# A change to a kernel

A Trainium2 kernel in raw Bass. Each change is traced through the code before it is run; then its result is given, and at the end why.

## The inputs

From the reference program:

~~~python
kernel_name = 'mk_conv_attn_hybrid_d4_conv_nhwc768_r4_2fae20'
~~~

The reference program's inputs, by name, type and shape:

~~~text
x: float32 [4, 16, 16, 192]
L0_conv_in_proj_w: float32 [192, 192]
L0_conv_conv_w: float32 [96, 1, 3, 3]
L0_conv_conv_b: float32 [96]
L0_conv_x_proj_w: float32 [4, 44, 96]
L0_conv_dt_projs_w: float32 [4, 96, 12]
L0_conv_dt_projs_b: float32 [4, 96]
L0_conv_A_logs: float32 [384, 16]
L0_conv_Ds: float32 [384]
L0_conv_out_norm_g: float32 [96]
L0_conv_out_norm_b: float32 [96]
L0_conv_out_proj_w: float32 [192, 96]
L1_conv_w_qkv: float32 [192, 576]
L1_conv_w_out: float32 [192, 192]
L2_attn_w_qkv: float32 [576, 192]
L2_attn_b_qkv: float32 [576]
L2_attn_w_proj: float32 [192, 192]
L2_attn_b_proj: float32 [192]
L2_attn_w_fc1: float32 [768, 192]
L2_attn_b_fc1: float32 [768]
L2_attn_w_fc2: float32 [192, 768]
L2_attn_b_fc2: float32 [192]
L2_attn_g1: float32 [192]
L2_attn_beta1: float32 [192]
L2_attn_g2: float32 [192]
L2_attn_beta2: float32 [192]
L2_attn_scales: float32 [13]
L2_ffn_gate_w: float32 [16, 192]
L2_ffn_w1: float32 [16, 512, 192]
L2_ffn_w2: float32 [16, 192, 512]
L2_ffn_w3: float32 [16, 512, 192]
L2_ffn_sw1: float32 [1024, 192]
L2_ffn_sw2: float32 [192, 1024]
L2_ffn_sw3: float32 [1024, 192]
L3_attn_w_qkv: float32 [192, 576]
L3_attn_b_qkv: float32 [576]
L3_attn_w_out: float32 [192, 192]
L3_attn_b_out: float32 [192]
L3_ffn_Wr: float32 [8, 192]
L3_ffn_Wi: float32 [8, 768, 192]
L3_ffn_bi: float32 [8, 768]
L3_ffn_Wo: float32 [8, 192, 768]
L3_ffn_bo: float32 [8, 192]
~~~

## The kernel

This version passes the check below. Parts that the changes do not touch are left out, as marked.

~~~python
import concourse.bass as bass
from concourse import mybir
from contextlib import ExitStack
import math
F32 = mybir.dt.float32
BF16 = mybir.dt.bfloat16
F16 = mybir.dt.float16
I16 = mybir.dt.int16
I8 = mybir.dt.int8
I32 = mybir.dt.int32
U32 = mybir.dt.uint32
ALU = mybir.AluOpType
ACT = mybir.ActivationFunctionType
AX = mybir.AxisListType
ds = bass.ds
NB = 4
HW = 16
L = HW * HW
T = NB * L
C = 192
P = 128
CH = C // 2
NT = T // P
# ... lines 24 to 31 left out
    def ps(self, name, shape, dt=F32):
# ... lines 33 to 72 left out
        self.rs = sb("gn_rs", [CH, self.N])
    def vector(self, v, src, dst, ps, ready, order=range(2 * NB)):
# ... lines 75 to 99 left out
    def tensor(self, pe, group, ps, ready=None):
# ... lines 101 to 117 left out
        self.rs = ctx.sb("ln_rs", [P, NT])
# ... lines 119 to 178 left out
        ps = ctx.ps("ps_l1", [P, 8, BANK])
# ... lines 180 to 203 left out
        turned, stats, var, std, rstd, normed, back, gate, res_ps, res = (
            S("turned"), S("stats"), S("var"), S("std"), S("rstd"), S("normed"), S("back"), S("gate"), S("res_ps"), S("res"))
# ... lines 206 to 223 left out
        before = inner.sb("before_f", [P, P])
# ... lines 225 to 280 left out
                v.tensor_copy(const["before"][:, :], before[:, :]).then_inc(constants, 1)
# ... lines 282 to 350 left out
        rs = ctx.sb("l1_rs", [P, NT])
# ... lines 352 to 646 left out
                def add(n):
                    m = n % STEPS
                    if n < N - 1:
                        pe.wait_ge(weighted, n + 1)
                    for half in range(NHALF):
                        if n == N - 1:
                            pe.wait_ge(weighted_last, half + 1)
                        mm = pe.matmul(ps[0:DI, 6 + half, :], selT[:, n % NG, :], hC[:, n % 3, half * BANK:(half + 1) * BANK],
                                       start=(n == STEPS), stop=(m == STEPS - 1))
                        if half or n == N - 1:
                            mm.then_inc(y_added, 1)
# ... lines 658 to 688 left out
QT = L // P
KN = 11 * HW
# ... lines 691 to 693 left out
def neighbour_layer(nc, K, X, D):
    with ExitStack() as stack:
# ... lines 696 to 701 left out
        wo = ctx.sb("n_wo", [P, 3, C])
# ... lines 703 to 710 left out
        nm = ctx.sb("n_nm", [P, 2, QT, NH])
        nmT = ctx.sb("n_nmT", [P, 2, L], F16)
        PT = ctx.sb("n_PT", [P, 3, 2 * KN])
# ... lines 714 to 718 left out
        OT = ctx.sb("n_OT", [P, 2, NG3, L])
        gn = GroupNorm(ctx, "l2")
        ps = ctx.ps("ps_l2", [P, 8, BANK])
        S = lambda n: ctx.sem(f"l2_{n}")
        loaded, masked, x_turned, x_sb, cleared = S("loaded"), S("masked"), S("x_turned"), S("x_sb"), S("cleared")
        proj, high, split, v_proj, v_sb = S("proj"), S("high"), S("split"), S("v_proj"), S("v_sb")
        picked, picked_act, picked_vec = S("picked"), S("picked_act"), S("picked_vec")
        scores, peak, nm_turned, nm_sb, scored, expd, summed = (
            S("scores"), S("peak"), S("nm_turned"), S("nm_sb"), S("scored"), S("expd"), S("summed"))
        sums_turned, widened = S("sums_turned"), S("widened")
        o_sb, bc, inverse, normed, o_proj, added = S("o_sb"), S("bc"), S("inverse"), S("normed"), S("o_proj"), S("added")
# ... lines 730 to 739 left out
        with nc.Block() as block:
# ... lines 741 to 764 left out
            def _(v):
                gn.vector(v, xT, xn, ps[0:CH, 7, :], lambda e, i: e.wait_ge(x_sb, 2 * NHALF))
                def low(i):
                    half, o = i // 4, ORDER[i % 4]
                    at = slice(half * BANK, (half + 1) * BANK)
                    v.wait_ge(high, i + 1)
                    v.scalar_tensor_tensor(lo[:, o, at], ps[0:CH, i if i < 4 else 2 + i % 2, :], QS if o < 2 else 1.0, hi[:, o, at],
                                           ALU.mult, ALU.subtract).then_inc(split, 1)
# ... lines 773 to 778 left out
                def top(n):
                    b, h = divmod(n, NH)
                    v.wait_ge(scores, n + 1)
                    v.tensor_reduce(nm[:, b % 2, :, h], ps[:, n % 2, 0:QT * KN].rearrange("p (q k) -> p q k", q=QT), AX.X, ALU.max,
                                    negate=True).then_inc(peak, 1)
# ... lines 784 to 793 left out
                def normalise(n):
                    b, g = divmod(n, NG3)
                    v.wait_ge(bc, n + 1)
                    if b >= 2:
                        v.wait_ge(o_proj, b - 1)
                    v.tensor_tensor(OT[:, b % 2, g, :], OTr[:, n % 2, :], ps[:, 7, 0:L], ALU.mult).then_inc(normed, 1)
                def add(b):
                    v.wait_ge(o_proj, b + 1)
                    v.tensor_tensor(X[:, 2 * b:2 * b + 2, :], X[:, 2 * b:2 * b + 2, :],
                                    ps[:, 4, 0:2 * C].rearrange("p (t c) -> p t c", t=2), ALU.add).then_inc(added, 1)
# ... lines 804 to 842 left out
            def _(act):
# ... lines 844 to 858 left out
                def exponentials(n):
                    act.wait_ge(scored, n + 1)
                    if n >= 3:
                        act.wait_ge(p_low, n - 2)
                    act.activation(PT[:, n % 3, :], ps[:, 2 + n % 2, 0:2 * KN], ACT.Exp, bias=lift[:, :]).then_inc(expd, 1)
                    if n % 2 == 0:
                        act.wait_ge(expd, n + 1)
                        if n >= 3:
                            act.wait_ge(summed, n - 2)
                        act.activation(Ph[:, n % 3, :], PT[:, n % 3, :], ACT.Copy).then_inc(p_act, 1)
                def take_output(n):
                    act.wait_ge(summed, HG * (n + 1))
                    if n >= 2:
                        act.wait_ge(normed, n - 1)
                    act.activation(OTr[:, n % 2, :], ps[:, 5 + n % 2, 0:L], ACT.Copy).then_inc(o_sb, 1)
# ... lines 874 to 904 left out
            def _(pe):
# ... lines 906 to 936 left out
                def score(n):
                    b, h = divmod(n, NH)
                    if h % 2 == 0 and b % 2 == 0:
                        u = UNITS * (b // 2) + 3 * (h // 2) + 2
                        pe.wait_ge(picked_act, u // 2 + 1)
                        pe.wait_ge(picked_vec, (u + 1) // 2)
                    if n < 2:
                        pe.wait_ge(v_sb, n + 1)
                        pe.wait_ge(masked, 32)
                    else:
                        pe.wait_ge(peak, n - 1)
                    for q in range(QT):
                        mm = pe.matmul(ps[:, n % 2, q * KN:(q + 1) * KN], Q[:, h, b * L + q * P:b * L + (q + 1) * P],
                                       Kp[:, h // 2, qspan(b, q)], start=True, stop=True)
                    mm.then_inc(scores, 1)
# ... lines 952 to 973 left out
                def output(n):
                    b, h = divmod(n, NH)
                    n4, s = divmod(n, HG)
                    bank = ps[:, 5 + n4 % 2, 0:L]
                    if s == 0:
                        if n4 >= 2:
                            pe.wait_ge(o_sb, n4 - 1)
                        elif n4 == 0:
                            pe.wait_ge(cleared, 5)
                        pe.matmul(bank, K["zero"][:, 0:P], K["zero"][:, 0:L], start=True, stop=False)
                    pe.wait_ge(p_low, n + 1)
                    for k in range(QT):
                        at = VPAD + ((2 * b + k) * NH + h) * P - 32 * s
                        out, span = bank[:, k * (L - KN):k * (L - KN) + KN], slice(k * KN, (k + 1) * KN)
                        pe.matmul(out, Vh[:, at:at + P], Ph[:, n % 3, span], start=False, stop=False)
                        pe.matmul(out, Vh[:, at:at + P], Pl[:, n % 3, span], start=False, stop=False)
                        mm = pe.matmul(out, Vl[:, at:at + P], Ph[:, n % 3, span], start=False, stop=(s == HG - 1 and k == QT - 1))
                    mm.then_inc(summed, 1)
# ... lines 992 to 1003 left out
                def project_out(b):
                    pe.wait_ge(normed, NG3 * (b + 1))
                    pe.wait_ge(added, b)
                    pe.wait_ge(nm_sb, min(b + 2, NB))
                    for t in range(2):
                        for g in range(NG3):
                            mm = pe.matmul(ps[:, 4, t * C:(t + 1) * C], OT[:, b % 2, g, t * P:(t + 1) * P], wo[:, g, :],
                                           start=(g == 0), stop=(g == NG3 - 1))
                    mm.then_inc(o_proj, 1)
# ... lines 1013 to 1050 left out
FT = FF // P
# ... lines 1052 to 1056 left out
def quantised_layer(nc, K, X, D):
    with ExitStack() as stack:
# ... lines 1059 to 1073 left out
        rs = ctx.sb("q_rs", [P, 2, NT])
        qh = ctx.sb("q_qh", [P, 4, BANK], I8)
        qk = ctx.sb("q_qk", [P, 6 * T], BF16)
# ... lines 1077 to 1081 left out
        nm = ctx.sb("q_nm", [P, 4, QT, 2])
# ... lines 1083 to 1087 left out
        sums = ctx.sb("q_sums", [P, NH, QT])
# ... lines 1089 to 1091 left out
        PT = ctx.sb("q_PT", [P, 2, QT, L], BF16)
        Os = ctx.sb("q_Os", [P, NT, C])
        OT = ctx.sb("q_OT", [CH, 2, T])
# ... lines 1095 to 1107 left out
        ps = ctx.ps("ps_l3", [P, 8, BANK])
        S = lambda n: ctx.sem(f"l3_{n}")
        loaded, vec, constants, scaled, stats, var, std, normed, turned_n, centred, n_ready = (
# ... lines 1111 to 1117 left out
        scores, shifted, negmax, offset, diff, quot, rest, expo, square, expd, factor = (
            S("scores"), S("shifted"), S("negmax"), S("offset"), S("diff"), S("quot"), S("rest"),
            S("expo"), S("square"), S("expd"), S("factor"))
        prob, turned, turned_sb, summed, o_sb = S("prob"), S("turned"), S("turned_sb"), S("summed"), S("o_sb")
# ... lines 1122 to 1142 left out
        with nc.Block() as block:
# ... lines 1144 to 1189 left out
            def _(v):
# ... lines 1191 to 1246 left out
                    step(v.tensor_scalar(nm[:, i, :, 1], K["ident"][:, 0:QT], 0.0, k(K_CLAMP), ALU.mult, ALU.subtract))
                v.tensor_scalar(XI[:, :], K["ident"][:, :], k(K_XC), -1.0, ALU.mult, ALU.mult).then_inc(constants, 1)
# ... lines 1249 to 1260 left out
                def normalise(g):
                    lo, hi = LN2[g]
                    v.wait_ge(std, g + 3)
                    step(v.reciprocal(rs[:, 0, lo:hi], sd[:, lo:hi]))
                    for t in range(lo, hi):
                        v.tensor_scalar(N[:, t, :], U[:, t, :], mv[:, t, 0:1], rs[:, 0, t:t + 1], ALU.subtract, ALU.mult).then_inc(normed, 1)
# ... lines 1267 to 1295 left out
                def maximum(h):
                    v.wait_ge(shifted, h + 1)
                    v.tensor_reduce(nm[:, h % 4, :, 0], lt[:, h % LT, :, :], AX.X, ALU.max, negate=True).then_inc(negmax, 1)
                def from_clamp(h):
# ... lines 1300 to 1302 left out
                    v.tensor_reduce(off[:, h % 4, :], nm[:, h % 4, :, :], AX.X, ALU.add).then_inc(offset, 1)
                def take_turned(g):
                    v.wait_ge(turned, g + 1)
                    if g >= 2:
                        v.wait_ge(summed, g - 1)
                    v.tensor_scalar(PT[:, g % 2, :, :], ps[:, 2 + g % 2, 0:L].bitcast(F16).rearrange("p (k q) -> p k q", k=QT),
                                    -CENTRE / 128, None, ALU.add).then_inc(turned_sb, 1)
                def exponential(e, q):
# ... lines 1311 to 1317 left out
                    v.scalar_tensor_tensor(ex[:, e % NH, q, :], ps[:, 5 + e % 2, q * L:(q + 1) * L], k(K_CI), e2[:, e % 4, q, :].bitcast(BF16),
                                           ALU.add, ALU.mult, accum_out=sums[:, e % NH, q:q + 1]).then_inc(expd, 1)
                group = lambda a, j: a[:, :, :].rearrange("p h q -> p (h q)")[:, (j % 2) * GROUP * QT:(j % 2 + 1) * GROUP * QT]
                def reciprocals(j):
                    v.wait_ge(expd, (j + 1) * GROUP * QT)
# ... lines 1323 to 1326 left out
                    v.reciprocal(ratios, group(sums, j)).then_inc(ratio, 1)
# ... lines 1328 to 1342 left out
                for n in range(STEPS):
# ... lines 1344 to 1373 left out
                    if n == 15:
# ... lines 1375 to 1377 left out
                        v.reciprocal(k(K_PER), k(K_FC2)).then_inc(prepared, 1)
# ... lines 1379 to 1448 left out
            def _(act):
# ... lines 1450 to 1453 left out
                for n in range(2 * NHALF):
                    half, c = divmod(n, 2)
                    act.wait_ge(turned_n, n + 1)
                    act.activation(nh[:, c, half * BANK:(half + 1) * BANK], ps[0:CH, 4 + n, :], ACT.Identity, scale=cols[:, c, 0:1],
                                   bias=cols[:, c, 1:2]).then_inc(centred, 1)
                def evacuate(n):
# ... lines 1460 to 1463 left out
                    act.activation(qh[:, n % 4, :], ps[:, home(n), :], ACT.Identity, scale=kf[:, K_QKV:K_QKV + 1],
                                   bias=bqk[:, o:o + 1]).then_inc(evac, 1)
# ... lines 1466 to 1468 left out
                def shift(h):
                    act.wait_ge(scores, h + 1)
# ... lines 1471 to 1474 left out
                def above_clamp(h):
# ... lines 1476 to 1478 left out
                    for q in range(QT):
                        act.activation(xi[:, h % 3, q, :], lt[:, h % LT, q, :], ACT.Relu, bias=off[:, h % 4, q:q + 1]).then_inc(diff, 1)
                def weigh(p):
                    act.wait_ge(factor, p // GROUP + 1)
                    if p >= 2:
                        act.wait_ge(turned, p - 1)
                    act.activation(pi[:, p % 2, 1, :], ex[:, p % NH, 1, :], ACT.Identity, scale=fac[:, p % NH, 1:2],
                                   bias=kf[:, K_FLOOR:K_FLOOR + 1]).then_inc(prob_act, 1)
                def squares(g):
                    act.wait_ge(rest, g + 1)
                    act.activation(ps[:, 5 + g % 2, :], ps[:, 5 + g % 2, :], ACT.Square,
                                   bias=kf[:, K_SQUARE:K_SQUARE + 1]).then_inc(square, 1)
# ... lines 1491 to 1493 left out
                def copy_turned(b):
                    act.wait_ge(o_turned, b + 1)
                    act.activation(OT[:, :, b * L:(b + 1) * L], ps[0:CH, 7, :].rearrange("p (c t) -> p c t", c=2), ACT.Copy).then_inc(oT_sb, 1)
# ... lines 1497 to 1509 left out
                def recentre(n):
                    half, c = divmod(n - 4, 2)
                    act.wait_ge(turned_n, n + 1)
                    act.activation(nf[:, c, half * BANK:(half + 1) * BANK], ps[0:CH, (5, 2)[half] + c, :], ACT.Identity, scale=cols[:, c, 2:3],
                                   bias=cols[:, c, 3:4]).then_inc(centred, 1)
# ... lines 1515 to 1546 left out
                for n in range(FF2):
# ... lines 1548 to 1550 left out
                    act.activation(hf[:, n % 4, :], ps[:, RING[n % 4], :], ACT.Gelu, scale=kf[:, K_FC1:K_FC1 + 1],
                                   bias=b1[:, n % FT:n % FT + 1]).then_inc(gelu, 1)
# ... lines 1553 to 1555 left out
                for p in range(NB):
                    act.wait_ge(down, p + 1)
                    act.activation(p8[:, p, :], ps[:, (4, 7, 2, 3)[p], 0:QT * C], ACT.Identity, scale=kf[:, K_FC2:K_FC2 + 1],
                                   bias=kf[:, K_ZERO:K_ZERO + 1]).then_inc(down_read, 1)
# ... lines 1560 to 1563 left out
            def _(pe):
                pe.wait_ge(K["q"]["quantised"], 20)
                keep_busy(pe, K, ps[:, 0, :], 18)
                for half in range(NHALF):
                    for t in range(4 * half, 4 * half + 4):
                        pe.wait_ge(normed, t + 1)
# ... lines 1570 to 1602 left out
                def score(h):
                    b, group = h // NH, h % NH // HG
                    if h < 2:
                        pe.wait_ge(evac, 6)
                    else:
                        pe.wait_ge(shifted, h - 1)
                    if h % (2 * NH) == 0:
                        pe.wait_ge(qk_ready, 6 * (h // (2 * NH) + 1))
                    at = slice(32 * (h % HG), 32 * (h % HG) + HE)
                    for q in range(QT):
                        mm = pe.matmul(ps[:, h % 2, q * L:(q + 1) * L],
                                       qk[at, group * T + b * L + q * P:group * T + b * L + (q + 1) * P],
                                       qk[at, (3 + group) * T + b * L:(3 + group) * T + (b + 1) * L], start=True, stop=True)
                    mm.then_inc(scores, 1)
                def turn(g):
                    pe.wait_ge(prob, by_pool(g + 1))
                    if g % 2:
                        pe.wait_ge(prob_act, by_act(g + 1))
                    if g < 2:
                        pe.wait_ge(v_ready, g + 1)
                    else:
                        pe.wait_ge(turned_sb, g - 1)
                    for kt in range(QT):
                        for q in range(QT):
                            mm = pe.transpose(ps[:, 2 + g % 2, 0:L].bitcast(F16)[:, kt * L + q * P:kt * L + (q + 1) * P],
                                              pi[:, g % 2, q, kt * P:(kt + 1) * P], K["identh"][:, :])
                    mm.then_inc(turned, 1)
                def remainder(r):
                    pe.wait_ge(quot, r + 1)
                    if r >= 2:
                        pe.wait_ge(expd, (r - 1) * QT)
                    pe.matmul(ps[:, 5 + r % 2, :], K["identh"][:, :], xi[:, r % 3, :, :].rearrange("p q k -> p (q k)"), start=True, stop=False)
                    pe.matmul(ps[:, 5 + r % 2, :], XI[:, :], qi[:, r % 3, :], start=False, stop=True).then_inc(rest, 1)
                def weighted(e):
                    b, h = divmod(e, NH)
                    pe.wait_ge(turned_sb, e + 1)
# ... lines 1639 to 1663 left out
                def turn_norm(lo, hi):
                    if lo == 0:
                        pe.wait_ge(expd, HEADS * QT)
                    else:
                        pe.wait_ge(turned_sb, HEADS)
                    for t in range(lo, hi):
                        half = t // 4
                        pe.wait_ge(normed, NT + t + 1)
# ... lines 1672 to 1746 left out
class Turned:
    def __init__(self, ctx):
        self.turned, self.copied = ctx.sem("uT_turned"), ctx.sem("uT_copied")
    def tensor(self, pe, use, ln, ln_use, U, ps, ident):
        for n in range(4):
# ... lines 1752 to 1755 left out
            mm.then_inc(self.turned, 1)
    def scalar(self, act, use, uT, ps):
        for n in range(4):
            act.wait_ge(self.turned, 4 * use + n + 1)
# ... lines 1760 to 1777 left out
def expert_layer(nc, K, X, D, ln, pre, use, routed, tiles, gated, R, out=None):
# ... lines 1779 to 1808 left out
    with ExitStack() as stack:
# ... lines 1810 to 1852 left out
        bias = ctx.sb(f"{pre}_bias", [P, 4, tiles])
# ... lines 1854 to 1863 left out
        ps = ctx.ps(f"ps_{pre}", [P, 8, BANK])
# ... lines 1865 to 1879 left out
        turned, turned_sb, up, activated, h_full, h_high, h_done, down, taken, added = (
# ... lines 1881 to 1890 left out
        with nc.Block() as block:
            @block.sync
            def _(sync):
                def load(w):
# ... lines 1895 to 1910 left out
                    if not gated:
                        if w >= 4:
                            sync.wait_ge(activated, tiles * (w - 3))
                        sync.dma_start(bias[:, w % 4, :], D[f"{pre}_b"][rows(P), :]).then_inc(b_in[w % 4], 16)
                def load_rows(n):
# ... lines 1916 to 1918 left out
                    if n >= DIRECT + M_X:
                        sync.wait_ge(turned, n - M_X + 1)
# ... lines 1921 to 1958 left out
            def _(pool):
                def high(k):
                    b, q = divmod(k, PAIRS)
                    if gated:
                        pool.wait_ge(h_full, k + 1)
                    else:
                        pool.wait_ge(activated, 2 * k + 2)
                    if b >= 2 and q == 0:
                        pool.wait_ge(down, b - 1)
                    src = h32[:, k % 3, :] if gated else act_out[:, k % 3, :]
                    pool.tensor_copy(h_hi[:, b % 2, q, :], src).then_inc(h_high, 1)
# ... lines 1970 to 2001 left out
            def _(v):
# ... lines 2003 to 2032 left out
                def low(k):
                    b, q = divmod(k, PAIRS)
                    if k < EARLY:
                        v.wait_ge(early_high, k + 1)
                    else:
                        v.wait_ge(h_high, k + 1 - EARLY)
                    src = h32[:, k % 3, :] if gated else act_out[:, k % 3, :]
                    v.tensor_tensor(h_lo[:, b % 2, q, :], src, h_hi[:, b % 2, q, :], ALU.subtract).then_inc(h_done, 1)
# ... lines 2041 to 2098 left out
                def one_hot(n):
                    if n >= 2:
                        v.wait_ge(turned, n - 1)
# ... lines 2102 to 2172 left out
            def _(act):
# ... lines 2174 to 2199 left out
                if gated:
                    act.wait_ge(route, 2)
                    act.activation(lg[:], lg[:], ACT.Exp, scale=UNIT).then_inc(route_act, 1)
                else:
                    act.wait_ge(route, 6)
                    act.activation(wts[:, :, 1], wts[:, :, 1], ACT.Exp).then_inc(route_act, 1)
                def turn_rows(b):
                    n = plan[b].arg
                    act.wait_ge(turned, n + 1)
                    if b >= 2:
                        act.wait_ge(up, PAIRS * (b - 1))
                    if n < DIRECT:
                        act.activation(xt[n % 2][:, 0:2, :].rearrange("p a t -> p (a t)"), ps[:, 4, :], ACT.Copy)
                        act.activation(xt[n % 2][:, 2, :], ps[:, 5, 0:BS], ACT.Copy).then_inc(turned_sb, 1)
                        return
                    act.activation(xt[n % 2][:, :, :].rearrange("p a t -> p (a t)"), half_bank(4 + n % 2), ACT.Copy).then_inc(turned_sb, 1)
# ... lines 2216 to 2224 left out
                for b in range(STEPS):
# ... lines 2226 to 2228 left out
                    for q in range(PAIRS):
# ... lines 2230 to 2235 left out
                        else:
                            act.wait_ge(b_in[w % 4], 16 * (w // 4 + 1))
                            for i in range(2):
                                act.activation(act_out[:, k % 3, i * BS:(i + 1) * BS], ps[:, k % 4, i * BS:(i + 1) * BS], ACT.Gelu, scale=UNIT,
                                               bias=bias[:, w % 4, 2 * q + i:2 * q + i + 1]).then_inc(activated, 1)
# ... lines 2241 to 2258 left out
            def _(pe):
# ... lines 2260 to 2280 left out
                def turn(b):
                    n = plan[b].arg
                    if n < DIRECT:
                        pe.wait_ge(hot_ready, NT * (n + 1))
                        pe.wait_ge(turned_sb, n)
                        for part in range(PARTS_X):
                            out = ps[:, 4 + part // 2, (part % 2) * BS:(part % 2 + 1) * BS]
                            for t in range(NT):
                                mm = pe.matmul(out, U16[:, 0, t, part * P:(part + 1) * P], hot[:, n % 2, t, :], start=(t == 0), stop=(t == NT - 1))
                        mm.then_inc(turned, 1)
                        return
                    pe.wait_ge(x_in[n % M_X], 16 * ((n - DIRECT) // M_X + 1))
                    if n == DIRECT:
                        pe.wait_ge(turned_sb, n)
                    elif n >= 2:
                        pe.wait_ge(turned_sb, n - 1)
                    for part in range(PARTS_X):
                        for i in range(2):
                            mm = pe.transpose(half_bank(4 + n % 2)[:, part * BS + i * P:part * BS + (i + 1) * P],
                                              xg[n % M_X][:, i, part * P:(part + 1) * P], K["identh"][:, :])
                    mm.then_inc(turned, 1)
                def up_block(b):
# ... lines 2303 to 2306 left out
                    if plan[b].kind == "routed":
                        pe.wait_ge(turned_sb, plan[b].arg + 1)
# ... lines 2309 to 2371 left out
                if not gated:
                    pe.wait_ge(picked, 2)
                    pe.wait_ge(activated, 2 * STEPS * PAIRS)
                    pe.wait_ge(turned_sb, ROUTED)
# ... lines 2376 to 2396 left out
class LastWeights:
# ... lines 2398 to 2406 left out
        self.bias = ctx.sb("gw_bias", [P, GE, GT])
# ... lines 2408 to 2427 left out
    def high(self, act, n):
        w, i = divmod(n, 3)
        src, hi, lo = self.parts(n)
        act.wait_ge(self.w_in[w], 64)
        if w >= 5:
            act.wait_ge(self.lo_done, 3 * (9 - w) + 3)
        act.activation(hi, src, ACT.Copy, scale=WS).then_inc(self.hi_done, 1)
    def low(self, v, n):
        src, hi, lo = self.parts(n)
        v.wait_ge(self.hi_done, n + 1)
        v.scalar_tensor_tensor(lo, src, WS, hi, ALU.mult, ALU.subtract).then_inc(self.lo_done, 1)
def last_layer(nc, K, X, D, ln, use, R, out):
# ... lines 2440 to 2442 left out
    with ExitStack() as stack:
# ... lines 2444 to 2490 left out
        ps = ctx.ps("ps_g", [P, 8, BANK])
# ... lines 2492 to 2504 left out
        turned, turned_sb, up, activated, h_high, h_done, down, taken = (
# ... lines 2506 to 2509 left out
        with nc.Block() as block:
            @block.sync
            def _(sync):
                def load_rows(b):
# ... lines 2514 to 2516 left out
                    if b >= G_DIRECT + G_X:
                        sync.wait_ge(turned, b - G_X + 1)
# ... lines 2519 to 2523 left out
                def load_down(d):
                    if d == 0:
                        sync.wait_ge(placed, 2)
                        sync.wait_ge(R.lo_done, 3 * GE)
# ... lines 2528 to 2588 left out
            def _(v):
# ... lines 2590 to 2603 left out
                def low(k):
                    b, g = divmod(k, 2)
                    if k < EARLY:
                        v.wait_ge(early_high, k + 1)
                    else:
                        v.wait_ge(h_high, k + 1 - EARLY)
                    v.tensor_tensor(h_lo[:, b % 2, g, :], act_out[:, k % 3, :], h_hi[:, b % 2, g, :], ALU.subtract).then_inc(h_done, 1)
# ... lines 2611 to 2613 left out
                def copy_up(d):
                    if d == 0:
                        v.wait_ge(R.lo_done, 3 * GE)
                        v.wait_ge(R.bias_in, 16)
# ... lines 2618 to 2623 left out
                    v.tensor_copy(late_bias[:, d % 2, :], R.bias[:, :, :].rearrange("p e f -> p (e f)")[:, ds(expert * GT, GT)]
# ... lines 2625 to 2645 left out
                step(v.reciprocal(wts[:, :, 0], wts[:, :, 0]))
# ... lines 2647 to 2664 left out
                step(v.tensor_reduce(slotf[:], tmp[:], AX.X, ALU.add))
# ... lines 2666 to 2668 left out
                step(v.tensor_reduce(whof[:, :], past[:], AX.X, ALU.add))
# ... lines 2670 to 2674 left out
                for b in range(G_BLOCKS):
                    if b >= 1:
                        low(2 * b - 1)
                    if 0 <= b + 1 - GE < G_OVER:
                        copy_up(b + 1 - GE)
                    if 18 + b < 3 * GE:
                        R.low(v, 18 + b)
                    low(2 * b)
                    if b + 3 < G_DIRECT:
                        one_hot(b + 3)
                low(2 * G_BLOCKS - 1)
# ... lines 2686 to 2708 left out
            def _(act):
# ... lines 2710 to 2722 left out
                act.activation(wts[:, :, 1], wts[:, :, 1], ACT.Exp).then_inc(route_act, 1)
                act.wait_ge(R.bias_in, 16)
                act.activation(warm[:, :], R.bias[:, 0, 0:1], ACT.Gelu)
                for n in range(21, 3 * GE):
                    R.high(act, n)
                def turn_rows(b):
                    act.wait_ge(turned, b + 1)
# ... lines 2730 to 2732 left out
                    act.activation(xt[b % 2][:, :, :].rearrange("p a t -> p (a t)"), src, ACT.Copy).then_inc(turned_sb, 1)
# ... lines 2734 to 2739 left out
                for b in range(G_BLOCKS):
                    if b >= GE:
                        act.wait_ge(up_copied, 2 * (b - GE + 1))
                    for g in range(2):
# ... lines 2744 to 2747 left out
                        for i in range(3):
                            f = 3 * g + i
                            column = R.bias[:, b, f:f + 1] if b < GE else late_bias[:, (b - GE) % 2, f:f + 1]
                            act.activation(act_out[:, k % 3, i * P:(i + 1) * P], ps[:, k % 4, i * P:(i + 1) * P], ACT.Gelu, scale=UNIT,
                                           bias=column).then_inc(activated, 1)
# ... lines 2753 to 2763 left out
            def _(pe):
# ... lines 2765 to 2785 left out
                def turn(b):
                    if b >= 2:
                        pe.wait_ge(turned_sb, b - 1)
                    if b < G_DIRECT:
                        pe.wait_ge(hot_ready, NT * (b + 1))
                        for part in range(PARTS_X):
                            for t in range(NT):
                                mm = pe.matmul(ps[:, 4 + b % 2, part * P:(part + 1) * P], U16[:, 0, t, part * P:(part + 1) * P],
                                               hot[:, b, t, :], start=(t == 0), stop=(t == NT - 1))
                    else:
                        pe.wait_ge(x_in[b % G_X], 16 * ((b - G_DIRECT) // G_X + 1))
                        for part in range(PARTS_X):
                            mm = pe.transpose(half_bank(4 + b % 2)[:, part * P:(part + 1) * P], xg[b % G_X][:, part * P:(part + 1) * P],
                                              K["identh"][:, :])
                    mm.then_inc(turned, 1)
                def up_block(b):
                    d = b - GE
                    if d < 0:
                        pe.wait_ge(R.lo_done, 3 * b + 2)
                    else:
                        pe.wait_ge(up_copied, 2 * d + 2)
                    pe.wait_ge(turned_sb, b + 1)
                    x = xt[b % 2]
                    for g in range(2):
# ... lines 2810 to 2812 left out
                        for i in range(3):
                            dst = ps[:, k % 4, i * P:(i + 1) * P]
                            f = 3 * g + i
                            w = [R.up[:, b, a, f * P:(f + 1) * P] if d < 0 else late_up[d % 2][:, a * GU + f * P:a * GU + (f + 1) * P]
# ... lines 2817 to 2823 left out
                def down_block(b):
                    d = b - GE
                    if d < 0:
                        pe.wait_ge(R.lo_done, 3 * b + 3)
# ... lines 2828 to 2833 left out
                    for f in range(GT):
                        hi, lo = (R.dn[:, b, a, f * C:(f + 1) * C] if d < 0 else late_dn[d % 3][:, a * GD + f * C:a * GD + (f + 1) * C]
# ... lines 2836 to 2850 left out
                turn(0)
                for b in range(G_BLOCKS):
                    up_block(b)
                    if b + 1 < G_BLOCKS:
                        turn(b + 1)
# ... lines 2856 to 2860 left out
                for t in range(NT):
                    mm = pe.transpose(ps[0:GE, t // 4, (t % 4) * P:(t % 4 + 1) * P], comb[:, t, :], K["ident"][:, :])
# ... lines 2863 to 2865 left out
                pe.wait_ge(turned_sb, G_BLOCKS)
# ... lines 2867 to 2872 left out
def attention_layer(nc, K, X, D, ln, tr, use, R):
    with ExitStack() as stack:
# ... lines 2875 to 2879 left out
        wo = ctx.sb("a_wo", [CH, 2, C])
        bqk = ctx.sb("a_bqk", [CH, 4])
        rows = ctx.sb("a_rows", [P, 2, C])
        qk = ctx.sb("a_qk", [CH, 4, T])
        vt = ctx.sb("a_v", [P, NT, C])
        nm = ctx.sb("a_nm", [P, NT])
        sums = ctx.sb("a_sums", [P, NT])
        rs = ctx.sb("a_rs", [P, NT])
        Pr = ctx.sb("a_P", [P, 2, QT, L])
        Pn = ctx.sb("a_Pn", [P, 2, QT, L])
        PT = ctx.sb("a_PT", [P, 2, QT, L])
        OT = ctx.sb("a_OT", [CH, 2, 2, L])
        ps = ctx.ps("ps_l5", [P, 8, BANK])
        S = lambda n: ctx.sem(f"l5_{n}")
        loaded, biased, proj, evac, vals, v_sb = S("loaded"), S("biased"), S("proj"), S("evac"), S("vals"), S("v_sb")
        scores, peak, expd, norm, normed, turned, turned_sb, out_ps, out_sb, res_ps, res = (
            S("scores"), S("peak"), S("expd"), S("norm"), S("normed"), S("turned"), S("turned_sb"), S("out_ps"), S("out_sb"),
            S("res_ps"), S("res"))
        with nc.Block() as block:
            @block.sync
            def _(sync):
                for dst, src in ((wqk, "a_wqk"), (wv, "a_wv"), (wo, "a_wo"), (bqk, "a_bqk")):
                    sync.dma_start(dst[:], D[src]).then_inc(loaded, 16)
                sync.dma_start(rows[:], D["a_rows"].partition_broadcast(P)).then_inc(loaded, 16)
                for w in range(2, 5):
                    R.load(sync, D, w)
                sync.dma_start(R.bias[:, :, :], D["g_b"].rearrange("(e p) f -> p e f", p=P)).then_inc(R.bias_in, 16)
                clear_last(sync, K)
                for w in range(5, GE):
                    R.load(sync, D, w)
            @block.vector
            def _(v):
                ln.vector(v, use, X, U, 1e-5)
                v.wait_ge(ln.out, NT * (use + 1))
                v.wait_ge(loaded, 80)
                v.tensor_tensor(X[:], X[:], rows[:, 1, :].unsqueeze(1).broadcast_to([P, NT, C]), ALU.add).then_inc(biased, 1)
                v.tensor_scalar(bqk[:, 0:2], bqk[:, 0:2], C ** -0.5, None, ALU.mult).then_inc(biased, 1)
                for n in range(14):
                    R.low(v, n)
                for q in range(NT // 2):
# ... lines 2920 to 2954 stand in the diff
                    R.high(act, n)
                ln.scalar(act, use)
                tr.scalar(act, use - 1, uT, ps)
                for n in range(2, 6):
                    R.high(act, n)
                act.wait_ge(biased, 2)
                for o in range(4):
                    for half in range(NHALF):
                        n = 2 * o + half
                        act.wait_ge(proj, n + 1)
# ... lines 2965 to 2991 stand in the diff
                tr.tensor(pe, use - 1, ln, use, U, ps, K["ident"])
                tr.wait(pe, use - 1)
                pe.wait_ge(loaded, 80)
                for o in range(4):
                    for half in range(NHALF):
                        n = 2 * o + half
                        if n >= 4:
                            pe.wait_ge(evac, n - 3)
                        for c in range(2):
                            mm = pe.matmul(ps[0:CH, n % 4, :], wqk[:, c, o * CH:(o + 1) * CH], uT[:, c, half * BANK:(half + 1) * BANK],
                                           start=(c == 0), stop=(c == 1))
                        mm.then_inc(proj, 1)
                for t in range(NT):
                    for c in range(2):
                        mm = pe.matmul(ps[:, 4 + t // 2, (t % 2) * C:(t % 2 + 1) * C], uT[:, c, t * P:(t + 1) * P], wv[:, c, :],
                                       start=(c == 0), stop=(c == 1))
# ... lines 3008 to 3054 stand in the diff
    with ExitStack() as stack:
        ctx = Ctx(nc, stack)
        X = ctx.sb("X", [P, NT, C])
        K = {"ident": ctx.sb("ident", [P, P]), "identb": ctx.sb("identb", [P, P], BF16), "identh": ctx.sb("identh", [P, P], F16),
             "before": ctx.sb("before", [P, P], BF16), "all": ctx.sb("all", [P, P], BF16),
             "scratch_x": nc.dram_tensor("scratch_x", (SLOTS, GX), F16, kind="Internal").ap(),
             "scratch_y": nc.dram_tensor("scratch_y", (2 * T + SLOTS, C), F32, kind="Internal").ap(),
             "scratch_g": nc.dram_tensor("scratch_g", (G_BLOCKS * P, GX), F16, kind="Internal").ap(),
             "scratch_o": nc.dram_tensor("scratch_o", (2 * T + G_BLOCKS * P, C), F32, kind="Internal").ap(),
             "q": {"sc": ctx.sb("q_sc", [P, 13]), "rc": ctx.sb("q_rc", [P, 13]), "steps": ctx.sb("q_steps", [P, 4]),
# ... lines 3065 to 3075 left out
        R = LastWeights(ctx)
        if LAYERS > 3:
            expert_layer(nc, K, X, D, ln, "m", 0, 16, 4, True, R)
        R.places(ctx)
        if LAYERS > 4:
            attention_layer(nc, K, X, D, ln, tr, 1, R)
        if LAYERS > 5:
            last_layer(nc, K, X, D, ln, 2, R, out)
        K["last"].hold.close()
        ctx.hold.close()
def _layouts(i):
# ... lines 3087 to 3118 left out
    for at in range(3):
        chan = 32 * at + HE * head + e
        for low in (0, 1):
            picks.append((np.arange(CH)[:, None] == chan[None, :]) & ((part == 2) == low)[None, :])
    for at in range(3):
        chan = 32 * at + HE * head + e
        for par in range(2):
            for low in (0, 1):
                picks.append((np.arange(CH)[:, None] == chan[None, :]) & ((part == 1) == low)[None, :] & (head == par)[None, :])
# ... lines 3128 to 3181 left out
    o["ident"] = f(np.eye(P))
# ... lines 3183 to 3210 left out
~~~

## The check

Each version is built for the chip and then run in the instruction-level simulator with its race detector on. The run must end, and the outputs must be finite and agree with the reference within bounds. A version can fail by a data race, a semaphore race, a deadlock, NaN or inf, wrong values, a read of memory that it has not written, or a refusal by the build. The simulator fills memory that was never written with NaN and refuses most reads of bytes that still belong to an earlier tile.

## Change 1, to the kernel above

~~~diff
--- before.py
+++ after.py
@@ -2920,35 +2920,40 @@
                     v.wait_ge(vals, q + 1)
                     v.tensor_tensor(vt[:, 2 * q:2 * q + 2, :], ps[:, 4 + q, 0:2 * C].rearrange("p (a c) -> p a c", a=2),
                                     rows[:, 0, :].unsqueeze(1).broadcast_to([P, 2, C]), ALU.add).then_inc(v_sb, 1)
-                R.low(v, 14)
                 v.wait_ge(biased, 2)
-                for n in range(NB + 3):
+                def maximum(b):
+                    v.wait_ge(scores, b + 1)
+                    v.tensor_reduce(nm[:, 2 * b:2 * b + 2], ps[:, b % 2, :].rearrange("p (q k) -> p q k", q=QT), AX.X, ALU.max,
+                                    negate=True).then_inc(peak, 1)
+                def normalise(b):
+                    v.wait_ge(expd, 2 * b + 2)
+                    v.reciprocal(rs[:, 2 * b:2 * b + 2], sums[:, 2 * b:2 * b + 2]).then_inc(norm, 1)
+                    v.wait_ge(norm, b + 1)
+                    if b >= 2:
+                        v.wait_ge(turned, b - 1)
+                    for q in range(QT):
+                        v.tensor_scalar(Pn[:, b % 2, q, :], Pr[:, b % 2, q, :], rs[:, 2 * b + q:2 * b + q + 1], None,
+                                        ALU.mult).then_inc(normed, 1)
+                def take_turned(b):
+                    v.wait_ge(turned, b + 1)
+                    if b >= 2:
+                        v.wait_ge(out_ps, b - 1)
+                    v.tensor_copy(PT[:, b % 2, :, :], ps[:, 2 + b % 2, :].rearrange("p (k q) -> p k q", k=QT)).then_inc(turned_sb, 1)
+                def add(b):
+                    v.wait_ge(res_ps, b + 1)
+                    v.tensor_tensor(X[:, 2 * b:2 * b + 2, :], X[:, 2 * b:2 * b + 2, :],
+                                    ps[:, 6 + b % 2, 0:2 * C].rearrange("p (a c) -> p a c", a=2), ALU.add).then_inc(res, 1)
+                maximum(0)
+                maximum(1)
+                for n in range(NB + 2):
                     if n < NB:
-                        b = n
-                        v.wait_ge(scores, b + 1)
-                        v.tensor_reduce(nm[:, 2 * b:2 * b + 2], ps[:, b % 2, :].rearrange("p (q k) -> p q k", q=QT), AX.X, ALU.max,
-                                        negate=True).then_inc(peak, 1)
-                    if 1 <= n <= NB:
-                        b = n - 1
-                        v.wait_ge(expd, 2 * b + 2)
-                        v.reciprocal(rs[:, 2 * b:2 * b + 2], sums[:, 2 * b:2 * b + 2]).then_inc(norm, 1)
-                        v.wait_ge(norm, b + 1)
-                        if b >= 2:
-                            v.wait_ge(turned, b - 1)
-                        for q in range(QT):
-                            v.tensor_scalar(Pn[:, b % 2, q, :], Pr[:, b % 2, q, :], rs[:, 2 * b + q:2 * b + q + 1], None,
-                                            ALU.mult).then_inc(normed, 1)
-                        v.wait_ge(turned, b + 1)
-                        if b >= 2:
-                            v.wait_ge(out_ps, b - 1)
-                        v.tensor_copy(PT[:, b % 2, :, :], ps[:, 2 + b % 2, :].rearrange("p (k q) -> p k q", k=QT)).then_inc(turned_sb, 1)
-                        if b < 3:
-                            R.low(v, 15 + b)
-                    if n >= 3:
-                        b = n - 3
-                        v.wait_ge(res_ps, b + 1)
-                        v.tensor_tensor(X[:, 2 * b:2 * b + 2, :], X[:, 2 * b:2 * b + 2, :],
-                                        ps[:, 6 + b % 2, 0:2 * C].rearrange("p (a c) -> p a c", a=2), ALU.add).then_inc(res, 1)
+                        normalise(n)
+                        R.low(v, 14 + n)
+                        take_turned(n)
+                    if n + 2 < NB:
+                        maximum(n + 2)
+                    if n >= 2:
+                        add(n - 2)
             @block.scalar
             def _(act):
                 for n in range(2):
@@ -2965,27 +2970,39 @@
                         act.activation(qk[:, o, half * BANK:(half + 1) * BANK], ps[0:CH, n % 4, :], ACT.Identity,
                                        scale=C ** -0.5 if o < 2 else 1.0, bias=bqk[:, o:o + 1]).then_inc(evac, 1)
                         R.high(act, 6 + n)
-                for n in range(14, 18):
-                    R.high(act, n)
-                for n in range(NB + 2):
-                    if n < NB:
-                        b = n
-                        act.wait_ge(peak, b + 1)
-                        if b >= 2:
-                            act.wait_ge(normed, 2 * b - 2)
-                        for q in range(QT):
-                            act.activation(Pr[:, b % 2, q, :], ps[:, b % 2, q * L:(q + 1) * L], ACT.Exp,
-                                           bias=nm[:, 2 * b + q:2 * b + q + 1],
-                                           accum_out=sums[:, 2 * b + q:2 * b + q + 1]).then_inc(expd, 1)
-                        if n < 3:
-                            R.high(act, 18 + n)
-                    if n >= 2:
-                        b = n - 2
-                        act.wait_ge(out_ps, b + 1)
-                        if b >= 2:
-                            act.wait_ge(res_ps, b - 1)
-                        act.activation(OT[:, b % 2, :, :], ps[0:CH, 4 + b % 2, :].rearrange("p (c t) -> p c t", c=2),
-                                       ACT.Copy).then_inc(out_sb, 1)
+                act.preload_act_table_set("exp_and_others")
+                R.high(act, 14)
+                def exponentials(b):
+                    act.wait_ge(peak, b + 1)
+                    if b >= 2:
+                        act.wait_ge(normed, 2 * b - 2)
+                    for q in range(QT):
+                        act.activation(Pr[:, b % 2, q, :], ps[:, b % 2, q * L:(q + 1) * L], ACT.Exp,
+                                       bias=nm[:, 2 * b + q:2 * b + q + 1],
+                                       accum_out=sums[:, 2 * b + q:2 * b + q + 1]).then_inc(expd, 1)
+                def take_output(b):
+                    act.wait_ge(out_ps, b + 1)
+                    if b >= 2:
+                        act.wait_ge(res_ps, b - 1)
+                    act.activation(OT[:, b % 2, :, :], ps[0:CH, 4 + b % 2, :].rearrange("p (c t) -> p c t", c=2),
+                                   ACT.Copy).then_inc(out_sb, 1)
+                exponentials(0)
+                exponentials(1)
+                for n in range(NB + 1):
+                    if n == 0:
+                        R.high(act, 15)
+                    if n + 2 < NB:
+                        exponentials(n + 2)
+                    if n >= 1:
+                        take_output(n - 1)
+                    if n == 1:
+                        R.high(act, 16)
+                    if n == 2:
+                        R.high(act, 17)
+                        R.high(act, 18)
+                    if n == 3:
+                        R.high(act, 19)
+                        R.high(act, 20)
             @block.tensor
             def _(pe):
                 keep_busy(pe, K, ps[:, 7, :], 11)
@@ -3008,47 +3025,54 @@
                     if t % 2:
                         mm.then_inc(vals, 1)
                 pe.wait_ge(evac, 8)
-                pe.wait_ge(v_sb, NT // 2)
-                for n in range(NB + 3):
+                def score(b):
+                    if b >= 2:
+                        pe.wait_ge(expd, 2 * b - 2)
+                    for q in range(QT):
+                        for c in range(2):
+                            mm = pe.matmul(ps[:, b % 2, q * L:(q + 1) * L], qk[:, c, b * L + q * P:b * L + (q + 1) * P],
+                                           qk[:, 2 + c, b * L:(b + 1) * L], start=(c == 0), stop=(c == 1))
+                    mm.then_inc(scores, 1)
+                def turn(b):
+                    pe.wait_ge(normed, 2 * b + 2)
+                    if b >= 2:
+                        pe.wait_ge(turned_sb, b - 1)
+                    for k in range(QT):
+                        for q in range(QT):
+                            mm = pe.transpose(ps[:, 2 + b % 2, k * L + q * P:k * L + (q + 1) * P],
+                                              Pn[:, b % 2, q, k * P:(k + 1) * P], K["ident"][:, :])
+                    mm.then_inc(turned, 1)
+                def output(b):
+                    pe.wait_ge(turned_sb, b + 1)
+                    if b == 0:
+                        pe.wait_ge(v_sb, NT // 2)
+                    if b >= 2:
+                        pe.wait_ge(out_sb, b - 1)
+                    for c in range(2):
+                        for k in range(QT):
+                            mm = pe.matmul(ps[0:CH, 4 + b % 2, c * L:(c + 1) * L], vt[:, 2 * b + k, c * CH:(c + 1) * CH],
+                                           PT[:, b % 2, k, :], start=(k == 0), stop=(k == QT - 1))
+                    mm.then_inc(out_ps, 1)
+                def project_out(b):
+                    pe.wait_ge(out_sb, b + 1)
+                    if b >= 2:
+                        pe.wait_ge(res, b - 1)
+                    for q in range(QT):
+                        for c in range(2):
+                            mm = pe.matmul(ps[:, 6 + b % 2, q * C:(q + 1) * C], OT[:, b % 2, c, q * P:(q + 1) * P], wo[:, c, :],
+                                           start=(c == 0), stop=(c == 1))
+                    mm.then_inc(res_ps, 1)
+                score(0)
+                score(1)
+                for n in range(NB + 2):
                     if n < NB:
-                        b = n
-                        if b >= 2:
-                            pe.wait_ge(expd, 2 * b - 2)
-                        for q in range(QT):
-                            for c in range(2):
-                                mm = pe.matmul(ps[:, b % 2, q * L:(q + 1) * L], qk[:, c, b * L + q * P:b * L + (q + 1) * P],
-                                               qk[:, 2 + c, b * L:(b + 1) * L], start=(c == 0), stop=(c == 1))
-                        mm.then_inc(scores, 1)
+                        turn(n)
+                    if n + 2 < NB:
+                        score(n + 2)
                     if 1 <= n <= NB:
-                        b = n - 1
-                        pe.wait_ge(normed, 2 * b + 2)
-                        if b >= 2:
-                            pe.wait_ge(turned_sb, b - 1)
-                        for k in range(QT):
-                            for q in range(QT):
-                                mm = pe.transpose(ps[:, 2 + b % 2, k * L + q * P:k * L + (q + 1) * P],
-                                                  Pn[:, b % 2, q, k * P:(k + 1) * P], K["ident"][:, :])
-                        mm.then_inc(turned, 1)
-                    if 2 <= n <= NB + 1:
-                        b = n - 2
-                        pe.wait_ge(turned_sb, b + 1)
-                        if b >= 2:
-                            pe.wait_ge(out_sb, b - 1)
-                        for c in range(2):
-                            for k in range(QT):
-                                mm = pe.matmul(ps[0:CH, 4 + b % 2, c * L:(c + 1) * L], vt[:, 2 * b + k, c * CH:(c + 1) * CH],
-                                               PT[:, b % 2, k, :], start=(k == 0), stop=(k == QT - 1))
-                        mm.then_inc(out_ps, 1)
-                    if n >= 3:
-                        b = n - 3
-                        pe.wait_ge(out_sb, b + 1)
-                        if b >= 2:
-                            pe.wait_ge(res, b - 1)
-                        for q in range(QT):
-                            for c in range(2):
-                                mm = pe.matmul(ps[:, 6 + b % 2, q * C:(q + 1) * C], OT[:, b % 2, c, q * P:(q + 1) * P], wo[:, c, :],
-                                               start=(c == 0), stop=(c == 1))
-                        mm.then_inc(res_ps, 1)
+                        output(n - 1)
+                    if n >= 2:
+                        project_out(n - 2)
         ctx.end(K)
 LAYERS = 6
 def program(nc, D, out):
~~~

### Trace

1. The hunks, in order.
 - Vector: `R.low(v, 14)` leaves the front. The stages become `maximum`, `normalise`, `take_turned` and `add`, with two maxima ahead of the loop and lows 14 to 17 inside it. Touched: `nm`, `rs`, `sums`, `Pr`, `Pn`, `PT`, `X`, banks 0-3 and 6-7, and semaphores `peak`, `norm`, `normed`, `turned_sb`, `res`, `lo_done`.
 - Scalar: `act.preload_act_table_set("exp_and_others")` is added. Highs 14 to 20 are spread out, and `exponentials` runs two ahead. Touched: `Pr`, `sums`, `OT`, banks 0, 1, 4, 5, and `expd`, `out_sb`, `hi_done`.
 - Tensor: `pe.wait_ge(v_sb, NT // 2)` moves into `output(0)`. Scores run two ahead, and outputs and projections follow. Touched: banks 0-7, and `scores`, `turned`, `out_ps`, `res_ps`.

2. Counts of the weight stages. Vector ran lows 0-13, then 14, then `15 + b` for b = 0, 1, 2, so 0-17. It now runs 0-13 and `14 + n` for n = 0..3, again 0-17. The last layer starts at `18 + b`, which agrees. Scalar ran 0-13 (two, four, then `6 + n` for eight), 14-17 and 18-20. It now runs 14; 15; 16; 17, 18; 19, 20. The next layer's `range(21, 3 * GE)` continues from there. Both remain in ascending order, so `hi_done` and `lo_done` thresholds keep naming the same stages.

3. Could a spread-out high overwrite something? `high` waits `lo_done` at `3 * (9 - w) + 3` for w >= 5. For n = 15, 16, 17, w = 5 and the threshold is 15, which means lows 0-14 are complete. For 18-20, w = 6 and the threshold is 12. The waits sit inside `high`, so moving the calls carries them along. What `parts` returns is left out; the printed waits still impose the same ordering, and each low waits `hi_done` at n + 1.

4. Can high 15 and low 14 block each other? Low 14 sits after `normalise(0)`, which needs `expd` 2. Scalar issues high 14, `exponentials(0)` and `exponentials(1)` before high 15. Those need `peak` 1 and 2, from `maximum(0)` and `maximum(1)`, which need `scores` 1 and 2, from PE's first two calls. Low 14 then needs `hi_done` 15, already supplied by high 14. High 15 receives `lo_done` 15. This pair makes progress.

5. First trips on all three engines.
 - Vector n = 0: `normalise(0)` gives `normed` 2; low 14; `take_turned(0)` needs `turned` 1 from PE `turn(0)`, which needs `normed` 2. `maximum(2)` needs `scores` 3, and PE `score(2)` needs `expd` 2.
 - Scalar n = 0: high 15, then `exponentials(2)` with `peak` 3 and `normed` 2.
 - Vector n = 1: `normalise(1)` needs `expd` 4; low 15 needs `hi_done` 16, from high 15, which precedes `exponentials(2)`; `take_turned(1)` needs `turned` 2; `maximum(3)` needs `scores` 4.
 - PE n = 1: `turn(1)` on `normed` 4, `score(3)` on `expd` 4, `output(0)` on `turned_sb` 1 and `v_sb` 4.
 All are supplied by earlier calls.

6. Middle trip, the most entangled. Vector n = 2: `normalise(2)` needs `expd` 6 and `turned` 1. Low 16 needs high 16, which on scalar follows `exponentials(3)` (`peak` 4, `normed` 4) and `take_output(0)` (`out_ps` 1). Neither depends on vector's n = 2. `take_turned(2)` needs `turned` 3 and `out_ps` 1. PE `turn(2)` needs `normed` 6, already issued by vector before low 16. `add(0)` needs `res_ps` 1: PE goes through `output(1)` (`turned_sb` 2) to `project_out(0)` (`out_sb` 1), with no need of `add(0)` itself.

7. Last trips. Vector n = 3: low 17 needs high 17, after `take_output(1)` on `out_ps` 2, which PE gave at n = 2. `take_turned(3)` needs `turned` 4 (PE `turn(3)`: `normed` 8, `turned_sb` 2). `add(1)` needs `res_ps` 2: PE `output(2)` on `turned_sb` 3 and `out_sb` 1, then `project_out(1)` on `out_sb` 2. Scalar's `take_output(2)` needs `out_ps` 3 and `res_ps` 1; `take_output(3)` needs 4 and 2. PE n = 4: `output(3)` needs `turned_sb` 4 and `out_sb` 2; `project_out(2)` needs `out_sb` 3 and `res` 1. PE n = 5: `project_out(3)` needs `out_sb` 4 and `res` 2. Adds 2 and 3 close the chain. No cycle appears.

8. Are the score banks safe? `score(0)` and `score(1)` write banks 0 and 1 after `pe.wait_ge(evac, 8)`, so the projections' last readers are finished. For b = 2 the wait is `expd` 2, meaning both halves of `exponentials(0)` completed; each of those waited `peak` 1, so vector's read of bank 0 is ordered too. For b = 3, `expd` 4 covers bank 1 likewise. The Trainium skill, on its PSUM page, makes concurrent reads by two engines in one bank a collision as well. Scalar's exponent for b starts only after `peak` b + 1, so it never meets `maximum(b)`.

9. Does delaying the `v_sb` wait expose the value banks? Vector reads banks 4-7 to form `vt`. Scores touch 0-1 and turns 2-3. The first write to 4 is `output(0)`, preceded by `pe.wait_ge(v_sb, NT // 2)` = 4; bank 6 is written later on the same engine. That is also the first read of `vt`.

10. Remaining rings of two.
 - `Pr`: `exponentials(2)` waits `normed` 2, both scalings of `normalise(0)`; b = 3 waits 4.
 - `Pn`: `normalise(b)` waits `turned` b - 1.
 - `PT`: `take_turned(b)` waits `out_ps` b - 1.
 - Banks 2, 3: `turn(b)` waits `turned_sb` b - 1.
 - Banks 4, 5: `output(b)` waits `out_sb` b - 1.
 - `OT`: `take_output(b)` waits `res_ps` b - 1.
 - Banks 6, 7: `project_out(b)` waits `res` b - 1.
 For b = 2 each demands completion of b = 0, exactly the previous occupant. `nm`, `rs` and `sums` use distinct columns per b.

11. Same-engine reads on vector: the skill's VectorE page denies that the drain protects a read after write. `rs` is protected by `v.wait_ge(norm, b + 1)`; `X` by the retained `v.wait_ge(biased, 2)`; lows by `hi_done`. All semaphores here have one incrementing engine, in unchanged per-b order.

12. Operands and names. Every matmul, transpose and activation keeps its slices; the output start partition stays 0, and `start`/`stop` groups run one after another within a bank. The new nested names, such as `turn` and `output`, do not shadow the semaphores `turned` and `out_ps`. The sole new call is `preload_act_table_set`, whose definition is not shown. The set name exists, per the ScalarE page, and that page says copy and identity appear in every set, so the Copy highs and Exp remain served. It takes no memory operand and increments nothing.

13. Weighing: thresholds, rings and deadlock chains all close. The riskiest new access is `score(3)` overwriting bank 1 ahead of `output(0)`, closed by `pe.wait_ge(expd, 2 * b - 2)` together with `act.wait_ge(peak, b + 1)`. Residual doubt lies in the builder's acceptance of the preload. The forecast is a pass.

Verdict before the run: it passes the check (chance of passing: 90 in 100).

### Result

The version passed the check. It also gave the right result on a Trainium2 chip.

## Why change 1 passed

A near version deadlocked:

~~~text
DeadlockException: Deadlock detected!
simulate(): machine quiescent with 61 timeline(s) still parked — deadlock:
  core 0 I-12129: parked on SemWait { wait: SyncWait { sync_type: semaphore, id: 144, ant_name: Some("gw_lo"), wait_mode: sem_ge_imm, wait_value: Some(18), wait_reg: None }, receive_overhead_ns: 0 }
  core 0 I-12219: parked on SemWait { wait: SyncWait { sync_type: semaphore, id: 188, ant_name: Some("l5_expd"), wait_mode: sem_ge_imm, wait_value: Some(2), wait_reg: None }, receive_overhead_ns: 7 }
[cut]
~~~

From that version to this one:

~~~diff
--- before.py
+++ after.py
@@ -2971,7 +2971,6 @@
                                        scale=C ** -0.5 if o < 2 else 1.0, bias=bqk[:, o:o + 1]).then_inc(evac, 1)
                         R.high(act, 6 + n)
+                act.preload_act_table_set("exp_and_others")
                 R.high(act, 14)
-                act.preload_act_table_set("exp_and_others")
-                R.high(act, 15)
                 def exponentials(b):
                     act.wait_ge(peak, b + 1)
@@ -2992,12 +2991,17 @@
                 for n in range(NB + 1):
                     if n == 0:
-                        R.high(act, 16)
-                        R.high(act, 17)
-                    if 1 <= n <= 3:
-                        R.high(act, 17 + n)
+                        R.high(act, 15)
                     if n + 2 < NB:
                         exponentials(n + 2)
                     if n >= 1:
                         take_output(n - 1)
+                    if n == 1:
+                        R.high(act, 16)
+                    if n == 2:
+                        R.high(act, 17)
+                        R.high(act, 18)
+                    if n == 3:
+                        R.high(act, 19)
+                        R.high(act, 20)
             @block.tensor
             def _(pe):
~~~

The risk is a cycle between the weight stages and the softmax. `high` waits `self.lo_done` at `3 * (9 - w) + 3` once `w >= 5`; for n = 15, w is 5 and the wait is 15, so low 14 must be complete. The change puts `R.low(v, 14 + n)` behind `normalise(0)`, which waits `expd` 2. Those two increments come only from `exponentials(0)`. Here `R.high(act, 15)` stands in the loop under `if n == 0:`, after `exponentials(0)` and `exponentials(1)`, so `expd` 2 never depends on low 14.

The near version issued `R.high(act, 15)` ahead of the exponentials. Scalar then waited for low 14, Vector for `expd` 2, Scalar could not go on. The message fits: `l5_expd` is parked at 2, the wait of `normalise(0)`; `score(2)` waits for the same count, but it stands behind `turn(0)`, which needs `normed` 2. The parked `gw_lo` wait of 18 is not the 15 of high 15; it is likely a follower in a left-out weight load, since lows stop at 14 completions (0 to 13). Scalar's own wait is likely among the lines cut.

The rule comes from the code's waits and each engine's program order. In the kernel before the change, `R.low(v, 14)` stood ahead of the softmax loop, which let highs 14 to 17 precede every exponential.

The trace in hindsight. Step 4 decided it: high 15 needs `lo_done` 15, low 14 needs `expd` 2 first, and the two exponentials precede high 15. Steps 5 to 7 carry the same check to the other trips. Recounted, the thresholds 15 and 12, the lows 0 to 17 and the highs 14 to 20 hold. Steps 3 and 4 pass over `act.wait_ge(self.w_in[w], 64)`; the `R.load` calls behind it are printed but their body is left out, so progress there rested on unseen lines. Steps 12 and 13 left the builder's acceptance of the preload open. The pass settles both for this version, and the right result on a Trainium2 chip covers that run.

To carry over. When background stages on two engines are moved in among the main stages, work out for each moved call which stage of the other engine its inner wait needs, and check that nothing ahead of that stage waits on work issued after the moved call.
